# Separate instruction orders for the first image's slot on the GpSimd, Scalar, Vector and Tensor engines of a software-pipelined dynamic convolution

A Trainium2 kernel in raw Bass, reviewed for correctness before it was run.

## The reference

~~~python
import numpy as np
import jax
import jax.numpy as jnp
def _softmax(x, axis=-1):
    return jax.nn.softmax(x, axis=axis)
def _gelu(x):
    return jax.nn.gelu(x, approximate=True)
def _silu(x):
    return jax.nn.silu(x)
def _sigmoid(x):
    return jax.nn.sigmoid(x)
def _layernorm(x, axis=-1, eps=1e-5):
    m = jnp.mean(x, axis=axis, keepdims=True)
    v = jnp.var(x, axis=axis, keepdims=True)
    return (x - m) / jnp.sqrt(v + eps)
def _scatter_add(tgt, idx, src, axis=0):
    return tgt.at[idx].add(src)
def _segment_sum(src, seg, n):
    return jax.ops.segment_sum(src, seg, n)
kernel_name = 'mk_conv_preact_d1_conv_nchw128_4cbdc0'
def setup_inputs(seed: int = 0):
    np.random.seed(seed)
    _w = jnp.asarray
    def _rec_inputs():
        import jax
        import jax.numpy as jnp
        _gk = jax.random.key(seed)
        x = -9.26e-05 + 0.9999 * jax.random.normal(jax.random.fold_in(_gk, 1), (32, 128, 96, 96), jnp.float32)
        return x
    x = _rec_inputs()
    def _L0_conv_setup():
        import jax, jax.numpy as jnp
        import numpy as np
        from jax import lax
        K = 3
        PAD = (K - 1) // 2
        def _conv1x1(x, w, b):
            return jnp.einsum('nchw,oc->nohw', x, w) + b[None, :, None, None]
        key = jax.random.key(seed)
        ks = jax.random.split(key, 8)
        N, C, H, W = (32, 128, 96, 96)
        m = 4
        Cm = C // m
        planes = 128
        x = jax.random.normal(ks[0], (N, C, H, W), jnp.float32)
        w1 = jax.random.normal(ks[1], (Cm, C), jnp.float32) * 0.05
        b1 = jax.random.normal(ks[2], (Cm,), jnp.float32) * 0.05
        wk = jax.random.normal(ks[3], (Cm,), jnp.float32) * 0.05
        bk = jax.random.normal(ks[4], (Cm,), jnp.float32) * 0.05
        b_adap = jax.random.normal(ks[5], (Cm,), jnp.float32) * 0.05
        w_fuse = jax.random.normal(ks[6], (planes, Cm), jnp.float32) * 0.05
        b_fuse = jax.random.normal(ks[7], (planes,), jnp.float32) * 0.05
        return {'x': x, 'w1': w1, 'b1': b1, 'wk': wk, 'bk': bk, 'b_adap': b_adap, 'w_fuse': w_fuse, 'b_fuse': b_fuse}
    _L0_conv_all = _L0_conv_setup()
    _L0_conv_in = {k: v for k, v in _L0_conv_all.items() if k in ('w1', 'b1', 'wk', 'bk', 'b_adap', 'w_fuse', 'b_fuse', )}
    del _L0_conv_all
    return {
        "x": x,
        "L0_conv_w1": _L0_conv_in["w1"],
        "L0_conv_b1": _L0_conv_in["b1"],
        "L0_conv_wk": _L0_conv_in["wk"],
        "L0_conv_bk": _L0_conv_in["bk"],
        "L0_conv_b_adap": _L0_conv_in["b_adap"],
        "L0_conv_w_fuse": _L0_conv_in["w_fuse"],
        "L0_conv_b_fuse": _L0_conv_in["b_fuse"],
    }
def reference(x, L0_conv_w1, L0_conv_b1, L0_conv_wk, L0_conv_bk, L0_conv_b_adap, L0_conv_w_fuse, L0_conv_b_fuse):
    import jax
    import jax.numpy as jnp
    def _L0_conv_ref(x, w1, b1, wk, bk, b_adap, w_fuse, b_fuse):
        import jax, jax.numpy as jnp
        import numpy as np
        from jax import lax
        K = 3
        PAD = (K - 1) // 2
        def _conv1x1(x, w, b):
            return jnp.einsum('nchw,oc->nohw', x, w) + b[None, :, None, None]
        N, C, H, W = x.shape
        Cm = w1.shape[0]
        f = jax.nn.relu(_conv1x1(x, w1, b1))
        pooled = x.reshape(N, C, K, H // K, K, W // K).max(axis=(3, 5))
        g = jax.nn.relu(_conv1x1(pooled, w1, b1))
        W_dyn = wk[None, None, :, None, None] * g[:, :, None, :, :] + bk[None, None, :, None, None]
        y = lax.conv_general_dilated(f.reshape(1, N * Cm, H, W), W_dyn.reshape(N * Cm, Cm, K, K), window_strides=(1, 1), padding=((PAD, PAD), (PAD, PAD)), dimension_numbers=('NCHW', 'OIHW', 'NCHW'), feature_group_count=N).reshape(N, Cm, H, W) + b_adap[None, :, None, None]
        return _conv1x1(y, w_fuse, b_fuse)
    def _gn(v, G=32, eps=1e-5):
        B_, C_, H_, W_ = v.shape
        g = v.reshape(B_, G, C_ // G, H_, W_)
        m = jnp.mean(g, axis=(2, 3, 4), keepdims=True)
        s = jnp.var(g, axis=(2, 3, 4), keepdims=True)
        return ((g - m) / jnp.sqrt(s + eps)).reshape(v.shape)
    def _ln_c(v, eps=1e-6):
        m = jnp.mean(v, axis=1, keepdims=True)
        s = jnp.var(v, axis=1, keepdims=True)
        return (v - m) / jnp.sqrt(s + eps)
    def _ln_t(v, eps=1e-5):
        m = jnp.mean(v, axis=-1, keepdims=True)
        s = jnp.var(v, axis=-1, keepdims=True)
        return (v - m) / jnp.sqrt(s + eps)
    def _to_tokens(v):
        B_, C_, H_, W_ = v.shape
        return v.reshape(B_, C_, H_ * W_).transpose(0, 2, 1)
    def _from_tokens(t, like):
        B_, C_, H_, W_ = like.shape
        return t.transpose(0, 2, 1).reshape(B_, C_, H_, W_)
    x = x + _L0_conv_ref(_gn(x), L0_conv_w1, L0_conv_b1, L0_conv_wk, L0_conv_bk, L0_conv_b_adap, L0_conv_w_fuse, L0_conv_b_fuse)
    return x
_drawn_inputs = setup_inputs
def setup_inputs(seed=0):
    import zlib
    import numpy as np
    out = dict(_drawn_inputs(seed))
    spreads = {}
    factors = {'L0_conv_b_adap': 3.937}
    for name, (base, spread) in spreads.items():
        noise = np.random.default_rng([zlib.crc32(name.encode()), seed]).standard_normal(out[name].shape)
        drawn = base * np.exp(spread * noise) if base else spread * noise
        out[name] = jnp.asarray(drawn.astype(out[name].dtype))
    for name, factor in factors.items():
        out[name] = (out[name] * factor).astype(out[name].dtype)
    return out
~~~

## The kernel before

This version passed the check below.

~~~python
import numpy as np
import concourse.bass as bass
from concourse import mybir
from contextlib import ExitStack
N, C, HGT, WID = 32, 128, 96, 96
PIX = HGT * WID
CM = 32
P = 128
GROUP = C // 32
EPS = 1e-5
TAPS = 9
CHUNKS = P // CM
CROWS = HGT // CHUNKS
CPIX = CROWS * WID
FROWS, FW = CROWS + 2, WID + 2
THIRDS = 3
TPIX = PIX // THIRDS
BLK = HGT // 3
AUNITS = [(0, 5), (5, 4), (9, 4), (13, 4), (17, 4), (21, 5)]
NA = len(AUNITS)
BROWS = 4
NB = CROWS // BROWS
BPIX = BROWS * WID
BANK = 512
CU = 2 * BANK
NC = PIX // CU
NX = 4
SETS = P // 32
HEAD, REST = 0, 1
SLOTS = 4
LAST, TSLOT = 2, 3
POOL_ADDS = (4, 7)
def dve_adds(u):
    return u - sum(v < u for v in POOL_ADDS)
def conv_kernel(nc, x_d, w1_d, vec_d, wf_d, const_d, out_d):
    f32, f32r, bf16 = mybir.dt.float32, mybir.dt.float32r, mybir.dt.bfloat16
    ALU, ACT, AX = mybir.AluOpType, mybir.ActivationFunctionType, mybir.AxisListType
    ctx = ExitStack()
    with ctx:
        def sb(name, shape, dt=f32):
            return ctx.enter_context(nc.sbuf_tensor(name, shape, dt))
        def sem(name):
            return ctx.enter_context(nc.semaphore(name))
        x_sb = sb("x_sb", [P, NX, PIX])
        f_sb = sb("f_sb", [P, FROWS, FW])
        fields = [sb(f"fields{i}", [P, CPIX], f32r) for i in range(2)]
        heads = [sb(f"heads{i}", [P, BPIX], f32r) for i in range(2)]
        z_sb = sb("z_sb", [P, 2, BANK])
        squares = sb("squares", [P, TPIX // 2], bf16)
        pairs = sb("pairs", [P, TPIX // 2])
        tapw = [[sb(f"tapw{i}{h}", [P, CHUNKS * P], f32r) for h in range(2)] for i in range(2)]
        w1_sb = sb("w1_sb", [P, P])
        w1_fold = sb("w1_fold", [P, 2, P])
        wf_sb = sb("wf_sb", [P, CHUNKS, P])
        tapsel = sb("tapsel", [P, P])
        const_sb = sb("const_sb", [P, 2 * P + 6])
        group_avg = const_sb[:, 0:P]
        slotmask = const_sb[:, P:2 * P]
        restmask = const_sb[:, 2 * P:2 * P + 1]
        minus_half = const_sb[:, 2 * P + 1:2 * P + 2]
        badap_mask = const_sb[:, 2 * P + 2:2 * P + 3]
        one_half_more = const_sb[:, 2 * P + 3:2 * P + 4]
        per_pixel = const_sb[:, 2 * P + 4:2 * P + 5]
        vec_sb = sb("vec_sb", [P, 5])
        b1, wk, bk, badap, bfuse = (vec_sb[:, i:i + 1] for i in range(5))
        tapcols = sb("tapcols", [P, 3, 32])
        zbias = sb("zbias", [P, 1])
        badap0 = sb("badap0", [P, 1])
        stats = sb("stats", [P, 2, THIRDS, 3])
        pooled = sb("pooled", [P, 2, TAPS + 1])
        fbias = sb("fbias", [P, 2])
        gates = sb("gates", [P, 2, TAPS])
        warm = sb("warm", [P, 1])
        sm = sb("sm", [P, 24])
        var_eps = sb("var_eps", [P, 1])
        ab_ps = [ctx.enter_context(nc.psum_tensor(f"ab_ps{i}", [P, BANK], f32)) for i in range(3)]
        c_ps = [ctx.enter_context(nc.psum_tensor(f"c_ps{i}", [P, 2, BANK], f32)) for i in range(2)]
        small_ps = ctx.enter_context(nc.psum_tensor("small_ps", [P, BANK], f32))
        mean_ps, var_ps = small_ps[:, 0:1], small_ps[:, 1:2]
        gate_ps = small_ps[:, 2:2 + TAPS + 1]
        zb_ps = small_ps[:, 16:17]
        w_loaded = sem("w_loaded")
        warm_zeroed = sem("warm_zeroed")
        wf_zeroed = sem("wf_zeroed")
        wf_loaded = sem("wf_loaded")
        tapcols_zeroed = sem("tapcols_zeroed")
        ready_dve = sem("ready_dve")
        ready_pool = sem("ready_pool")
        zb_summed = sem("zb_summed")
        x_loaded = [[sem(f"x_loaded{b}{t}") for t in range(THIRDS)] for b in range(NX)]
        x_stored = [[sem(f"x_stored{b}{t}") for t in range(THIRDS)] for b in range(NX)]
        pairs_ready = sem("pairs_ready")
        squared = sem("squared")
        summed = sem("summed")
        maxed = sem("maxed")
        pool_step = sem("pool_step")
        mean_own = sem("mean_own")
        mean_summed = sem("mean_summed")
        mean_ready = sem("mean_ready")
        spread_own = sem("spread_own")
        var_summed = sem("var_summed")
        var_ready = sem("var_ready")
        fold_ready = sem("fold_ready")
        gates_summed = sem("gates_summed")
        fbias_ready = sem("fbias_ready")
        gates_ready = sem("gates_ready")
        tapsel_ready = sem("tapsel_ready")
        tapw_summed = sem("tapw_summed")
        tapw_head = sem("tapw_head")
        tapw_rest = sem("tapw_rest")
        ab_summed = sem("ab_summed")
        f_ready = sem("f_ready")
        edges_zeroed = sem("edges_zeroed")
        head_ready = sem("head_ready")
        fields_ready = sem("fields_ready")
        c_summed = sem("c_summed")
        c_added = sem("c_added")
        c_copied = sem("c_copied")
        c_pool_added = sem("c_pool_added")
        class Img:
            def __init__(self, it, k):
                self.it, self.k = it, k
                self.buf, self.par = k % NX, k % 2
            def __add__(self, d):
                return Img(self.it, self.k + d)
            def n(self, per, more):
                if isinstance(self.it, int):
                    return (NX * self.it + self.k) * per + more
                assert self.k * per + more > 0
                return self.it * (NX * per) + (self.k * per + more)
            def use(self, more):
                if isinstance(self.it, int):
                    return 16 * (self.it + self.k // NX + more)
                assert self.k // NX + more > 0
                return self.it * 16 + 16 * (self.k // NX + more)
            def dram(self, ap, t):
                if isinstance(self.it, int):
                    return ap[NX * self.it + self.k, :, t * TPIX:(t + 1) * TPIX]
                return ap[bass.ds(self.it * NX + self.k, 1), :, t * TPIX:(t + 1) * TPIX].rearrange(
                    "o c w -> (o c) w")
        def wait(eng, s, value):
            if not isinstance(value, int) or value > 0:
                eng.wait_ge(s, value)
        def xt(img, t):
            return x_sb[:, img.buf, t * TPIX:(t + 1) * TPIX]
        def run_slots(eng, slot, first=2):
            trips = (N - 4) // NX
            for s in range(-2, first):
                slot(Img(0, s), s)
            with eng.Fori(0, trips) as it:
                for j in range(first, first + NX):
                    slot(Img(it, j), None)
            for s in range(first + trips * NX, N + 1):
                slot(Img(0, s), s)
        def has(s, d):
            return s is None or 0 <= s + d < N
        block = ctx.enter_context(nc.Block())
        @block.sync
        def _(sp):
            def load(img, t):
                wait(sp, x_stored[img.buf][t], img.use(0))
                sp.dma_start(xt(img, t), img.dram(x_d, t)).then_inc(x_loaded[img.buf][t], 16)
            for n in range(2):
                for t in range(THIRDS):
                    load(Img(0, n), t)
                if n == 0:
                    sp.dma_start(const_sb[:], const_d).then_inc(w_loaded, 16)
                    sp.dma_start(vec_sb[:], vec_d).then_inc(w_loaded, 16)
                    sp.dma_start(w1_sb[:], w1_d).then_inc(w_loaded, 16)
                    sp.wait_ge(wf_zeroed, 1)
                    for q in range(CHUNKS):
                        sp.dma_start(wf_sb[q * CM:(q + 1) * CM, q, :], wf_d).then_inc(wf_loaded, 16)
            def slot(img, s):
                if has(s, 3) and (s is None or s > -2):
                    for t in range(THIRDS):
                        load(img + 3, t)
            run_slots(sp, slot, first=1)
            for img in range(N - NX, N):
                for t in range(THIRDS):
                    sp.wait_ge(x_stored[img % NX][t], 16 * (img // NX + 1))
        @block.gpsimd
        def _(pool):
            nc.gpsimd.memset(f_sb[:], 0.0).then_inc(ready_pool, 1)
            def pair(img, t):
                third = xt(img, t)
                wait(pool, x_loaded[img.buf][t], img.use(1))
                wait(pool, summed, img.n(THIRDS, t))
                nc.gpsimd.tensor_tensor(pairs[:], third[:, 0:TPIX // 2], third[:, TPIX // 2:TPIX],
                                        ALU.add).then_inc(pairs_ready, 1)
            STEPS = 15
            def then(ins, img, k):
                ins.then_inc(pool_step, 1)
                pool.wait_ge(pool_step, img.n(STEPS, k))
            def fold_means(img):
                st = stats[:, img.par]
                wait(pool, squared, img.n(6, 6))
                wait(pool, summed, img.n(THIRDS, THIRDS))
                then(nc.gpsimd.tensor_tensor(sm[:, 0:3], st[:, 0, :], st[:, 1, :], ALU.add), img, 1)
                then(nc.gpsimd.tensor_tensor(sm[:, 20:23], sm[:, 0:3], st[:, 2, :], ALU.add), img, 2)
                nc.gpsimd.tensor_tensor(sm[:, 4:5], sm[:, 20:21], per_pixel, ALU.mult).then_inc(mean_own, 1)
                then(nc.gpsimd.tensor_tensor(sm[:, 3:4], sm[:, 21:22], sm[:, 22:23], ALU.add), img, 3)
                pool.wait_ge(mean_own, img.n(1, 1))
                then(nc.gpsimd.tensor_tensor(sm[:, 5:6], sm[:, 3:4], per_pixel, ALU.mult), img, 4)
                then(nc.gpsimd.tensor_tensor(sm[:, 6:7], sm[:, 4:5], x_sb[:, img.buf, 0:1], ALU.subtract),
                     img, 5)
                then(nc.gpsimd.tensor_tensor(sm[:, 7:8], sm[:, 6:7], sm[:, 6:7], ALU.mult), img, 6)
                then(nc.gpsimd.tensor_tensor(sm[:, 8:9], sm[:, 5:6], sm[:, 7:8], ALU.subtract), img, 7)
            def fold_spread(img):
                pool.wait_ge(mean_ready, img.n(1, 1))
                then(nc.gpsimd.tensor_tensor(sm[:, 9:10], sm[:, 4:5], pooled[:, img.par, TAPS:TAPS + 1],
                                             ALU.subtract), img, 8)
                then(nc.gpsimd.tensor_tensor(sm[:, 10:11], sm[:, 9:10], sm[:, 9:10], ALU.mult), img, 9)
                nc.gpsimd.tensor_tensor(sm[:, 11:12], sm[:, 8:9], sm[:, 10:11], ALU.add
                                        ).then_inc(spread_own, 1)
            def fold_weights(img):
                pool.wait_ge(var_ready, img.n(1, 1))
                v, r0, rstd = var_eps[:], sm[:, 12:13], sm[:, 16:17]
                then(nc.gpsimd.tensor_tensor(r0, v, minus_half, ALU.pow), img, 10)
                then(nc.gpsimd.tensor_tensor(sm[:, 17:18], v, minus_half, ALU.mult), img, 11)
                then(nc.gpsimd.tensor_tensor(sm[:, 13:14], r0, r0, ALU.mult), img, 12)
                then(nc.gpsimd.tensor_tensor(sm[:, 14:15], sm[:, 13:14], sm[:, 17:18], ALU.mult), img, 13)
                then(nc.gpsimd.tensor_tensor(sm[:, 15:16], sm[:, 14:15], one_half_more, ALU.add), img, 14)
                then(nc.gpsimd.tensor_tensor(rstd, r0, sm[:, 15:16], ALU.mult), img, 15)
                wait(pool, ab_summed, (img + -2).n(NA + NB, NA))
                nc.gpsimd.tensor_tensor(w1_fold[:, img.par, :], w1_sb[:], rstd.to_broadcast([P, P]),
                                        ALU.mult).then_inc(fold_ready, 1)
            def place_gates(img):
                wait(pool, gates_ready, img.n(1, 1))
                wait(pool, tapw_summed, img.n(1, 0))
                g = gates[:, img.par, :]
                sel = tapsel[:, :].rearrange("p (c j r) -> p c j r", c=SETS, j=SLOTS)
                msk = slotmask.rearrange("p (c j r) -> p c j r", c=SETS, j=SLOTS)
                rows = 2 * CHUNKS
                nc.gpsimd.tensor_tensor(sel[:, :, 0:LAST, :], msk[:, :, 0:LAST, :],
                                        g[:, 0:TAPS - 1].rearrange("p (c j r) -> p c j r", c=SETS, r=1
                                                                   ).to_broadcast([P, SETS, LAST, rows]),
                                        ALU.mult).then_inc(tapsel_ready, 1)
                nc.gpsimd.tensor_tensor(sel[:, :, LAST, :], msk[:, :, LAST, :],
                                        g[:, TAPS - 1:TAPS].rearrange("p (c r) -> p c r", c=1
                                                                      ).to_broadcast([P, SETS, rows]),
                                        ALU.mult).then_inc(tapsel_ready, 1)
            def pool_add(img, k):
                u = POOL_ADDS[k]
                wait(pool, c_copied, img.n(len(POOL_ADDS), k + 1))
                part = x_sb[:, img.buf, u * CU:(u + 1) * CU].rearrange("p (b w) -> p b w", b=2)
                nc.gpsimd.tensor_tensor(part, z_sb[:], part, ALU.add).then_inc(c_pool_added, 1)
            def slot(img, s):
                done, fold, later = img + -1, img + 1, img + 2
                if s == -1:
                    pair(fold, 2)
                    pool.wait_ge(w_loaded, 48)
                    nc.gpsimd.tensor_tensor(badap0[:], badap, badap_mask, ALU.mult).then_inc(ready_pool, 1)
                    fold_means(fold)
                    fold_spread(fold)
                    fold_weights(fold)
                    nc.gpsimd.tensor_copy(tapsel[:], slotmask).then_inc(ready_pool, 1)
                    pool.wait_ge(ready_pool, 3)
                    pair(later, 0)
                    pair(later, 1)
                    return
                if has(s, 0):
                    place_gates(img)
                if has(s, 1):
                    pair(fold, 2)
                    fold_means(fold)
                if has(s, 2):
                    pair(later, 0)
                if has(s, 1):
                    fold_spread(fold)
                if has(s, -1):
                    pool_add(done, 0)
                if has(s, 1):
                    fold_weights(fold)
                if has(s, 2):
                    pair(later, 1)
                if has(s, -1):
                    pool_add(done, 1)
            run_slots(pool, slot)
        @block.scalar
        def _(act):
            act.wait_ge(warm_zeroed, 1)
            nc.scalar.activation(warm[:], warm[:], ACT.Square)
            def square(img, t, h):
                if h == 0:
                    wait(act, x_loaded[img.buf][t], img.use(1))
                wait(act, squared, img.n(2 * THIRDS, 2 * t + h))
                half = xt(img, t)[:, h * (TPIX // 2):(h + 1) * (TPIX // 2)]
                nc.scalar.activation(squares[:], half, ACT.Square, bias=x_sb[:, img.buf, 0:1], scale=-1.0,
                                     accum_out=stats[:, img.par, t, 1 + h:2 + h]).then_inc(squared, 1)
            def total(img, t):
                act.wait_ge(pairs_ready, img.n(THIRDS, t + 1))
                nc.scalar.activation(pairs[:], pairs[:], ACT.Copy,
                                     accum_out=stats[:, img.par, t, 0:1]).then_inc(summed, 1)
            def take_f(img, u):
                r, n = AUNITS[u]
                if u == 0:
                    act.wait_ge(fbias_ready, img.n(1, 1))
                act.wait_ge(ab_summed, img.n(NA + NB, u + 1))
                nc.scalar.activation(f_sb[:, r:r + n, 1:1 + WID],
                                     ab_ps[u % 3][:, 0:n * WID].rearrange("p (r w) -> p r w", w=WID),
                                     ACT.Relu, bias=fbias[:, img.par:img.par + 1]).then_inc(f_ready, 1)
            def head(img, u):
                act.wait_ge(ab_summed, img.n(NA + NB, NA + u + 1))
                wait(act, fields_ready, img.n(NB, u - 1))
                nc.scalar.activation(heads[u % 2][:], ab_ps[(NA + u) % 3][:, 0:BPIX],
                                     ACT.Copy).then_inc(head_ready, 1)
            def copy_c(img, k):
                u = POOL_ADDS[k]
                act.wait_ge(c_summed, img.n(NC, u + 1))
                wait(act, c_pool_added, img.n(len(POOL_ADDS), k))
                nc.scalar.activation(z_sb[:], c_ps[(img.k + u) % 2][:], ACT.Identity,
                                     bias=zbias[:]).then_inc(c_copied, 1)
            def store(img, t):
                u = NC // THIRDS * (t + 1)
                if u > dve_adds(u):
                    wait(act, c_pool_added, img.n(len(POOL_ADDS), u - dve_adds(u)))
                wait(act, c_added, img.n(dve_adds(NC), dve_adds(u)))
                act.dma_start(img.dram(out_d, t), xt(img, t)).then_inc(x_stored[img.buf][t], 16)
            def tap_head(img):
                act.wait_ge(tapw_summed, img.n(1, 1))
                nc.scalar.activation(tapw[img.par][HEAD][:], small_ps[:], ACT.Copy).then_inc(tapw_head, 1)
            def slot(img, s):
                done, later = img + -1, img + 2
                def takes(us):
                    if has(s, 0):
                        for u in us:
                            take_f(img, u)
                def heads_of(u):
                    if has(s, 0):
                        head(img, u)
                def squares_of(t, h):
                    if has(s, 1 if t == 2 else 2):
                        square(img + 1 if t == 2 else later, t, h)
                def totals(t):
                    if has(s, 1 if t == 2 else 2):
                        total(img + 1 if t == 2 else later, t)
                def copies(k):
                    if has(s, -1):
                        copy_c(done, k)
                def stores(t):
                    if has(s, -1):
                        store(done, t)
                if s == -1:
                    squares_of(2, 0)
                    squares_of(2, 1)
                    totals(2)
                    for t in (0, 1):
                        squares_of(t, 0)
                        squares_of(t, 1)
                    return
                if s == 0:
                    act.wait_ge(ready_dve, 3)
                    act.wait_ge(ready_pool, 1)
                    takes([0, 1])
                    total(img + 1, 0)
                    squares_of(2, 0)
                    takes([2, 3])
                    squares_of(2, 1)
                    takes([4, 5])
                    total(img + 1, 1)
                    tap_head(img)
                    heads_of(0)
                    totals(2)
                else:
                    takes([0])
                    squares_of(2, 0)
                    takes([1])
                    squares_of(2, 1)
                    takes([2, 3])
                    totals(2)
                    takes([4, 5])
                    stores(0)
                    if has(s, 0):
                        tap_head(img)
                    heads_of(0)
                    copies(0)
                squares_of(0, 0)
                heads_of(1)
                squares_of(0, 1)
                heads_of(2)
                stores(1)
                totals(0)
                heads_of(3)
                squares_of(1, 0)
                copies(1)
                heads_of(4)
                squares_of(1, 1)
                heads_of(5)
                stores(2)
                totals(1)
            run_slots(act, slot)
        @block.vector
        def _(dve):
            nc.vector.memset(warm[:], 0.0).then_inc(warm_zeroed, 1)
            nc.vector.memset(wf_sb[:], 0.0).then_inc(wf_zeroed, 1)
            nc.vector.memset(tapcols[:], 0.0).then_inc(tapcols_zeroed, 1)
            for bank in ab_ps:
                last = nc.vector.memset(bank[:], 0.0)
            last.then_inc(ready_dve, 1)
            def weights():
                dve.wait_ge(w_loaded, 48)
                dve.wait_ge(tapcols_zeroed, 1)
                cols = tapcols[:, :, :].rearrange("p j (l q h) -> p j l q h", l=SLOTS, q=CHUNKS)
                for j in range(3):
                    for q in range(CHUNKS):
                        rows = slice(q * CM, (q + 1) * CM)
                        nc.vector.tensor_copy(cols[rows, j, j, q, :], vec_sb[rows, 1:2].to_broadcast([CM, 2]))
                        last = nc.vector.tensor_copy(cols[rows, j, TSLOT, q, :],
                                                     vec_sb[rows, 2:3].to_broadcast([CM, 2]))
                last.then_inc(ready_dve, 1)
                dve.wait_ge(zb_summed, 1)
                nc.vector.tensor_tensor(zbias[:], zb_ps, bfuse, ALU.add).then_inc(ready_dve, 1)
                dve.wait_ge(ready_dve, 3)
            def block_max(img, k):
                t, a = k // 3, k % 3
                if a == 0:
                    wait(dve, x_loaded[img.buf][t], img.use(1))
                if k == 0:
                    wait(dve, gates_summed, img.n(1, -1))
                blocks = xt(img, t).rearrange("p (h a w) -> p h a w", h=BLK, a=3)
                nc.vector.tensor_reduce(pooled[:, img.par, k:k + 1], blocks[:, :, a, :],
                                        AX.XY, ALU.max).then_inc(maxed, 1)
            def zero_edge(img, first):
                dve.wait_ge(f_ready, img.n(NA, 1 if first else NA))
                edge = f_sb[0:CM, 0, 1:1 + WID] if first else f_sb[P - CM:P, FROWS - 1, 1:1 + WID]
                nc.vector.memset(edge, 0.0).then_inc(edges_zeroed, 1)
            def take_mean(img):
                dve.wait_ge(mean_summed, img.n(1, 1))
                nc.vector.tensor_copy(pooled[:, img.par, TAPS:TAPS + 1], mean_ps).then_inc(mean_ready, 1)
            def take_var(img):
                dve.wait_ge(var_summed, img.n(1, 1))
                nc.vector.tensor_scalar(var_eps[:], var_ps, EPS, None, ALU.add).then_inc(var_ready, 1)
            def take_gates(img):
                bias = fbias[:, img.par:img.par + 1]
                dve.wait_ge(gates_summed, img.n(1, 1))
                nc.vector.scalar_tensor_tensor(bias, gate_ps[:, TAPS:TAPS + 1], -1.0, b1, ALU.mult,
                                               ALU.add).then_inc(fbias_ready, 1)
                dve.wait_ge(fbias_ready, img.n(1, 1))
                wait(dve, tapsel_ready, (img + -2).n(2, 2))
                nc.vector.tensor_scalar(gates[:, img.par, :], gate_ps[:, 0:TAPS], bias, 0.0, ALU.add,
                                        ALU.max).then_inc(gates_ready, 1)
            def tap_rest(img):
                dve.wait_ge(tapw_head, img.n(1, 1))
                nc.vector.tensor_tensor(tapw[img.par][REST][:], small_ps[:], tapw[img.par][HEAD][:],
                                        ALU.subtract).then_inc(tapw_rest, 1)
            def split(img, u):
                dve.wait_ge(head_ready, img.n(NB, u + 1))
                nc.vector.scalar_tensor_tensor(fields[img.par][:, u * BPIX:(u + 1) * BPIX], heads[u % 2][:],
                                               restmask, ab_ps[(NA + u) % 3][:, 0:BPIX], ALU.mult,
                                               ALU.add).then_inc(fields_ready, 1)
            def add(img, u):
                dve.wait_ge(c_summed, img.n(NC, u + 1))
                part = x_sb[:, img.buf, u * CU:(u + 1) * CU].rearrange("p (b w) -> p b w", b=2)
                nc.vector.scalar_tensor_tensor(part, c_ps[(img.k + u) % 2][:], zbias[:], part, ALU.add,
                                               ALU.add).then_inc(c_added, 1)
            def slot(img, s):
                done, later = img + -1, img + 2
                def adds(us):
                    if has(s, -1):
                        for u in us:
                            add(done, u)
                def splits(u):
                    if has(s, 0):
                        split(img, u)
                def maxima(ks):
                    for k in ks:
                        if has(s, 1 if k >= 6 else 2):
                            block_max(img + 1 if k >= 6 else later, k)
                if s == -1:
                    maxima([6, 7, 8])
                    weights()
                    take_mean(img + 1)
                    take_var(img + 1)
                    maxima([0, 1])
                    take_gates(img + 1)
                    maxima([2, 3, 4, 5])
                    return
                adds([0])
                if has(s, 0):
                    zero_edge(img, True)
                maxima([6])
                adds([1, 2])
                maxima([7])
                adds([3])
                maxima([8])
                if has(s, 0):
                    tap_rest(img)
                    zero_edge(img, False)
                splits(0)
                if has(s, 1):
                    take_mean(img + 1)
                maxima([0])
                splits(1)
                adds([5])
                maxima([1])
                if has(s, 1):
                    take_var(img + 1)
                splits(2)
                adds([6])
                maxima([2])
                splits(3)
                maxima([3])
                if has(s, 1):
                    take_gates(img + 1)
                splits(4)
                adds([8])
                maxima([4])
                splits(5)
                maxima([5])
            run_slots(dve, slot)
        @block.tensor
        def _(pe):
            def bias_product():
                pe.wait_ge(wf_loaded, 16 * CHUNKS)
                pe.wait_ge(ready_pool, 2)
                nc.tensor.matmul(zb_ps, wf_sb[:, 0, :], badap0[:], start=True, stop=True
                                 ).then_inc(zb_summed, 1)
                pe.wait_ge(ready_dve, 3)
            def unit_free(img, u):
                if u >= 3 and u - 3 < NA:
                    pe.wait_ge(f_ready, img.n(NA, u - 2))
                elif u >= 3:
                    pe.wait_ge(fields_ready, img.n(NB, u - 2 - NA))
                else:
                    wait(pe, fields_ready, img.n(NB, u - 2))
            def conv_a(img, u):
                r, n = AUNITS[u]
                if u == 0:
                    pe.wait_ge(fold_ready, img.n(1, 1))
                unit_free(img, u)
                for q in range(CHUNKS):
                    lo, hi = max(CROWS * q + r - 1, 0), min(CROWS * q + r - 1 + n, HGT)
                    at = (lo - (CROWS * q + r - 1)) * WID
                    last = nc.tensor.matmul(ab_ps[u % 3][q * CM:(q + 1) * CM, at:at + (hi - lo) * WID],
                                            w1_fold[:, img.par, 0:CM], x_sb[:, img.buf, lo * WID:hi * WID],
                                            start=True, stop=True)
                last.then_inc(ab_summed, 1)
            def taps_b(img, u):
                unit_free(img, NA + u)
                pe.wait_ge(f_ready, img.n(NA, min(u + 2, NA)))
                if u == 0:
                    pe.wait_ge(edges_zeroed, img.n(2, 1))
                if u == NB - 1:
                    pe.wait_ge(edges_zeroed, img.n(2, 2))
                for j in range(3):
                    for c in range(SETS):
                        kh, kw = (2 * c + j) // 3, (2 * c + j) % 3
                        rows, first = BROWS, 0
                        if j == LAST:
                            kh, kw, rows, first = 2, 2, 1, c
                        at = BROWS * u + first + kh
                        last = nc.tensor.matmul(
                            ab_ps[(NA + u) % 3][32 * c:32 * c + 32, first * WID:(first + rows) * WID],
                            tapcols[:, j, :], f_sb[:, at:at + rows, kw:kw + WID],
                            start=(j == 0), stop=(j == LAST))
                last.then_inc(ab_summed, 1)
            def conv_c(img, u):
                if u == 0:
                    pe.wait_ge(fields_ready, img.n(NB, NB))
                    pe.wait_ge(tapw_rest, img.n(1, 1))
                if u - 2 in POOL_ADDS:
                    pe.wait_ge(c_copied, img.n(len(POOL_ADDS), POOL_ADDS.index(u - 2) + 1))
                elif u >= 2:
                    pe.wait_ge(c_added, img.n(dve_adds(NC), dve_adds(u - 1)))
                elif NC + u - 2 in POOL_ADDS:
                    wait(pe, c_copied, img.n(len(POOL_ADDS), 0))
                else:
                    wait(pe, c_added, img.n(dve_adds(NC), u - 1))
                for h in range(2):
                    a = u * CU + h * BANK
                    while a < u * CU + (h + 1) * BANK:
                        q = a // CPIX
                        b = min((q + 1) * CPIX, u * CU + (h + 1) * BANK)
                        o = a - u * CU - h * BANK
                        for part in (HEAD, REST):
                            last = nc.tensor.matmul(c_ps[(img.k + u) % 2][:, h, o:o + b - a],
                                                    tapw[img.par][part][:, q * P:(q + 1) * P],
                                                    fields[img.par][:, a - q * CPIX:b - q * CPIX],
                                                    start=(part == HEAD), stop=(part == REST))
                        a = b
                last.then_inc(c_summed, 1)
            def sum_mean(img):
                pe.wait_ge(mean_own, img.n(1, 1))
                wait(pe, gates_ready, img.n(1, 0))
                wait(pe, tapw_rest, img.n(1, 0))
                nc.tensor.matmul(mean_ps, group_avg, sm[:, 4:5], start=True, stop=True
                                 ).then_inc(mean_summed, 1)
            def sum_var(img):
                pe.wait_ge(spread_own, img.n(1, 1))
                nc.tensor.matmul(var_ps, group_avg, sm[:, 11:12], start=True, stop=True
                                 ).then_inc(var_summed, 1)
            def sum_gates(img):
                pe.wait_ge(fold_ready, img.n(1, 1))
                pe.wait_ge(maxed, img.n(THIRDS, THIRDS))
                nc.tensor.matmul(gate_ps, w1_fold[:, img.par, :], pooled[:, img.par, :], start=True,
                                 stop=True).then_inc(gates_summed, 1)
            def sum_tapw(img):
                pe.wait_ge(tapsel_ready, img.n(2, 2))
                nc.tensor.matmul(small_ps[:], tapsel[:], wf_sb[:, :, :].rearrange("p q o -> p (q o)"),
                                 start=True, stop=True).then_inc(tapw_summed, 1)
            def slot(img, s):
                done = img + -1
                def a(u):
                    if has(s, 0):
                        conv_a(img, u)
                def b(u):
                    if has(s, 0):
                        taps_b(img, u)
                def c(u):
                    if has(s, -1):
                        conv_c(done, u)
                if s == -1:
                    bias_product()
                a(0)
                a(1)
                c(0)
                a(2)
                c(1)
                a(3)
                c(2)
                a(4)
                c(3)
                a(5)
                if has(s, 0):
                    sum_tapw(img)
                b(0)
                c(4)
                if has(s, 1):
                    sum_mean(img + 1)
                b(1)
                c(5)
                b(2)
                if has(s, 1):
                    sum_var(img + 1)
                c(6)
                b(3)
                c(7)
                if has(s, 1):
                    sum_gates(img + 1)
                b(4)
                c(8)
                b(5)
            run_slots(pe, slot)
def constants():
    k = np.arange(P)
    out = np.zeros((P, 2 * P + 6), np.float32)
    out[:, 0:P] = (k[:, None] // GROUP == k[None, :] // GROUP) / GROUP
    for c in range(SETS):
        for j in range(SLOTS):
            for q in range(CHUNKS):
                at = P + 32 * c + 8 * j + 2 * q
                out[q * CM:(q + 1) * CM, at:at + 2] = 1.0
    out[:, 2 * P] = -(k % 2)
    out[:, 2 * P + 1] = -0.5
    out[:, 2 * P + 2] = k < CM
    out[:, 2 * P + 3] = 1.5
    out[:, 2 * P + 4:] = 1.0 / PIX
    return out
def kernel(x, L0_conv_w1, L0_conv_b1, L0_conv_wk, L0_conv_bk, L0_conv_b_adap, L0_conv_w_fuse,
           L0_conv_b_fuse):
    import concourse.bacc as _bacc
    from concourse.bass_utils import run_bass_kernel_spmd as _run
    rep = [np.tile(np.asarray(v), CHUNKS) for v in (L0_conv_b1, L0_conv_wk, L0_conv_bk, L0_conv_b_adap)]
    arrays = {
        "x_in": np.ascontiguousarray(x).reshape(N, C, PIX),
        "w1_in": np.ascontiguousarray(np.tile(np.asarray(L0_conv_w1).T, (1, CHUNKS))),
        "vec_in": np.ascontiguousarray(np.stack([*rep, np.asarray(L0_conv_b_fuse)], axis=1)),
        "wf_in": np.ascontiguousarray(np.asarray(L0_conv_w_fuse).T),
        "const_in": constants(),
    }
    nc = _bacc.Bacc("TRN2", target_bir_lowering=False, num_devices=1)
    aps = [nc.dram_tensor(n, a.shape, mybir.dt.from_np(a.dtype), kind="ExternalInput").ap()
           for n, a in arrays.items()]
    out = nc.dram_tensor("x_out", (N, C, PIX), mybir.dt.float32, kind="ExternalOutput").ap()
    conv_kernel(nc, *aps, out)
    r = _run(nc, [arrays], core_ids=[0])
    return r.results[0]["x_out"].reshape(N, C, HGT, WID)
~~~

## The change

In slot 0 there is no finished image to add, copy or store, so the order tuned for the steady state fits it badly. The change gives that slot its own order on four engines. Image 0's convolution units run as early as they can, on GpSimd the statistics of image 1 follow with no unrelated work between their stages, and the first two thirds of image 2 fill what remains. All other slots keep their previous order, and every helper with its semaphore arithmetic is reused unchanged.

~~~diff
--- before.py
+++ after.py
@@ -259,8 +259,16 @@
                     pair(later, 1)
                     return
                 if has(s, 0):
                     place_gates(img)
+                if s == 0:
+                    pair(fold, 2)
+                    fold_means(fold)
+                    fold_spread(fold)
+                    fold_weights(fold)
+                    pair(later, 0)
+                    pair(later, 1)
+                    return
                 if has(s, 1):
                     pair(fold, 2)
                     fold_means(fold)
                 if has(s, 2):
@@ -352,29 +360,38 @@
                     act.wait_ge(ready_dve, 3)
                     act.wait_ge(ready_pool, 1)
                     takes([0, 1])
                     total(img + 1, 0)
+                    takes([2, 3])
                     squares_of(2, 0)
-                    takes([2, 3])
+                    takes([4])
+                    total(img + 1, 1)
+                    takes([5])
+                    tap_head(img)
                     squares_of(2, 1)
-                    takes([4, 5])
-                    total(img + 1, 1)
-                    tap_head(img)
                     heads_of(0)
                     totals(2)
-                else:
-                    takes([0])
-                    squares_of(2, 0)
-                    takes([1])
-                    squares_of(2, 1)
-                    takes([2, 3])
-                    totals(2)
-                    takes([4, 5])
-                    stores(0)
-                    if has(s, 0):
-                        tap_head(img)
-                    heads_of(0)
-                    copies(0)
+                    for u in range(1, NB):
+                        heads_of(u)
+                        if u in (2, 3):
+                            squares_of(0, u - 2)
+                    totals(0)
+                    squares_of(1, 0)
+                    squares_of(1, 1)
+                    totals(1)
+                    return
+                takes([0])
+                squares_of(2, 0)
+                takes([1])
+                squares_of(2, 1)
+                takes([2, 3])
+                totals(2)
+                takes([4, 5])
+                stores(0)
+                if has(s, 0):
+                    tap_head(img)
+                heads_of(0)
+                copies(0)
                 squares_of(0, 0)
                 heads_of(1)
                 squares_of(0, 1)
                 heads_of(2)
@@ -473,8 +490,23 @@
                     take_var(img + 1)
                     maxima([0, 1])
                     take_gates(img + 1)
                     maxima([2, 3, 4, 5])
+                    return
+                if s == 0:
+                    zero_edge(img, True)
+                    maxima([6, 7, 8])
+                    tap_rest(img)
+                    zero_edge(img, False)
+                    for u in range(4):
+                        splits(u)
+                        maxima([u])
+                    take_mean(img + 1)
+                    splits(4)
+                    take_var(img + 1)
+                    splits(5)
+                    take_gates(img + 1)
+                    maxima([4, 5])
                     return
                 adds([0])
                 if has(s, 0):
                     zero_edge(img, True)
@@ -610,8 +642,20 @@
                     if has(s, -1):
                         conv_c(done, u)
                 if s == -1:
                     bias_product()
+                if s == 0:
+                    for u in range(NA):
+                        a(u)
+                    sum_tapw(img)
+                    for u in range(4):
+                        b(u)
+                    sum_mean(img + 1)
+                    b(4)
+                    sum_var(img + 1)
+                    b(5)
+                    sum_gates(img + 1)
+                    return
                 a(0)
                 a(1)
                 c(0)
                 a(2)
~~~

## The check

The check is the build for the chip, then a run in the instruction-level simulator with its race detector on. The run must end, and the outputs must be finite and agree with the reference within bounds. The ways it can end:

A. it passes
B. a data race: two accesses to the same memory (SBUF, PSUM or DRAM) that nothing orders, a PSUM bank conflict among them
C. a semaphore race: a wait that different increments can meet, or an increment or clear that is not ordered with a wait and can change what the wait sees
D. deadlock or hang: instructions wait on each other for ever, whether the build finds the cycle, the simulator stops, or the run times out
E. NaN or inf turns up in an output or on the way
F. wrong values: finite, but they differ from the reference by more than the check allows
G. a read of memory that was never written or still holds another tile's data, or an access out of bounds
H. the build refuses the kernel: no space, an operand or instruction that the hardware rules do not allow, or a check of the builder such as low-precision accumulation
I. the chip stops the program with an error

## The review, before the run

**Scope.** The loop passes `s=None`, so `if s == 0` is taken only in the peeled slot. In the Scalar code the former `else` body is dedented behind a `return`. Slot -2 therefore still runs its squares and totals of image 0, and slots 1 and up are unchanged.

**Work conserved in slot 0.**
- Scalar: six takes, `tap_head`, six heads, squares (1,2,0..1), (2,0,0..1), (2,1,0..1), and totals (1,0), (1,1), (1,2), (2,0), (2,1).
- Vector: two edges, maxima 6–8 of image 1 and 0–5 of image 2, `tap_rest`, six splits, and take mean, var and gates.
- Tensor: six `a`, `sum_tapw`, six `b`, and three sums.
- GpSimd: `place_gates`, three pairs, and all 15 pool steps.

The dropped calls were no-ops, since `has(0, -1)` is false. Every counter leaves slot 0 at its old value.

**Deadlock, the largest risk.**
- `pair(1,1)` needs summed 4, which is `total(1,0)`, placed after takes 0 and 1. Those need only `a(0)`, `a(1)` and `fbias_ready` 1 from slot -1.
- `place_gates(0)` follows, so `sum_tapw` gets tapsel_ready 2 and `tap_head` can run after take 5.
- `pair(1,2)` needs summed 5, which is `total(1,1)`, placed after take 4. `total(1,2)` follows head 0.
- `fold_means(1)` needs squared 12 and summed 6. Both are issued before head 1.
- `b(3)` needs fields_ready 1 and does not depend on `sum_mean`. `take_mean` comes after split 3, which needs head 3 and `b(3)`. Both are ahead of or independent of the mean.
- `b(4)` and head 4 follow `sum_mean`. `sum_var` needs `fold_spread`, hence `take_mean`, which is already earlier on Vector.
- `b(5)` needs fields_ready 3 and edges_zeroed 2. Split 5 follows `take_var`, and head 5 follows `b(5)`.
- `sum_gates` needs fold_ready 2, reached from `take_var`. The ab_summed wait in `fold_weights(1)` has value -6 and is skipped.
- `total(2,0)` follows head 5 and needs `pair(2,0)`, which needs only summed 6 after `fold_weights(1)`. `pair(2,1)` then needs summed 7. There is no cycle.

**PSUM.**
- `small_ps` is one bank. Its order is gates read → `gates_ready` → tapsel → `sum_tapw` → head → `tapw_head` → rest → `tapw_rest` → `sum_mean`.
- Then `mean_ready` → `spread_own` → `sum_var` → `var_ready` → `fold_ready` → `sum_gates`. Each Vector read precedes the next Tensor write to that bank.
- The three `ab_ps` banks keep `unit_free`. `b(0..2)` wait f_ready 4, 5, 6, and `b(3..5)` wait fields_ready 1, 2, 3.
- Image 1's `a(0)` waits fields_ready 4.

**Buffers reused on one engine.**
- `squares` is rewritten only after its own `squared` wait, and the sequence of squares is unchanged.
- `pairs` alternates through `summed` and `pairs_ready`.
- `heads[u % 2]` waits fields_ready u-1.
- `stats` parity 0 is rewritten for image 2 after `fbias_ready` 1, which lies past `fold_means(0)`.
- `pooled` parity 0 is rewritten after `gates_summed` 1.
- `var_eps` is rewritten only after var_summed 2, which lies past GpSimd's reads for image 0.
- `sm` keeps its step waits, and moving `pair(2,0)` touches none of them.

**f_sb.** The top edge is zeroed after f_ready 1 and the bottom edge after 6. `b(0)` and `b(5)` wait for them. `b(4)` stops at row 21 and row 25 is read only by `b(5)`.

**Least trusted place.** `pe.wait_ge(maxed, img.n(THIRDS, THIRDS))` waits for 6 at image 1, while Vector increments nine times per image. It does not itself cover maxima 6–8. They are covered because `take_var(1)` comes later on Vector and its `var_ready` leads to `fold_ready`. The new order keeps maxima 6–8 before `take_var`, so the cover holds.

**Loads.** Images 2 and 3 go into fresh buffers with no store to wait for, so the early squares and maxima have their data. Shapes, dtypes and numerics are untouched.

Chances: A 93%, B 2.5%, C 1%, D 2%, E 0.3%, F 0.6%, G 0.3%, H 0.2%, I 0.1%.

Forecast: A.

## The result

The version passed the check.

## An earlier try

An earlier version of this change deadlocked:

~~~text
DeadlockException: Deadlock detected!
simulate(): machine quiescent with 10 timeline(s) still parked — deadlock:
  core 0 I-1847: parked on SemWait { wait: SyncWait { sync_type: semaphore, id: 138, ant_name: Some("mean_summed"), wait_mode: sem_ge_imm, wait_value: Some(3), wait_reg: None }, receive_overhead_ns: 7 }
  core 0 I-1849: parked on DeviceAcquire { device: Engine { engine: DVE, component: WAIT_STAGE }, role: OTHER, parts: DeviceParts { mask: 65535, mode: 0 } }
  core 0 I-2545: parked on SemWait { wait: SyncWait { sync_type: semaphore, id: 137, ant_name: Some("mean_own"), wait_mode: sem_ge_imm, wait_value: Some(3), wait_reg: None }, receive_overhead_ns: 12 }
  core 0 I-295: parked on SemWait { wait: SyncWait { sync_type: semaphore, id: 134, ant_name: Some("summed"), wait_mode: sem_ge_imm, wait_value: Some(9), wait_reg: None }, receive_overhead_ns: 35 }
  core 0 I-297: parked on DeviceAcquire { device: Engine { engine: Pool, component: WAIT_STAGE }, role: OTHER, parts: DeviceParts { mask: 65535, mode: 0 } }
  core 0 I-299: parked on DeviceAcquire { device: Engine { engine: Pool, component: WAIT_STAGE }, role: OTHER, parts: DeviceParts { mask: 65535, mode: 0 } }
[cut]
~~~

From that version to this one:

~~~diff
--- before.py
+++ after.py
@@ -266,9 +266,8 @@
                     fold_spread(fold)
                     fold_weights(fold)
                     pair(later, 0)
+                    pair(later, 1)
                     return
-                if s == 1:
-                    pair(fold, 1)
                 if has(s, 1):
                     pair(fold, 2)
                     fold_means(fold)
@@ -371,41 +370,13 @@
                     squares_of(2, 1)
                     heads_of(0)
                     totals(2)
-                    heads_of(1)
-                    heads_of(2)
-                    squares_of(0, 0)
-                    heads_of(3)
-                    squares_of(0, 1)
-                    heads_of(4)
-                    heads_of(5)
+                    for u in range(1, NB):
+                        heads_of(u)
+                        if u in (2, 3):
+                            squares_of(0, u - 2)
+                    totals(0)
                     squares_of(1, 0)
                     squares_of(1, 1)
-                    return
-                if s == 1:
-                    takes([0, 1, 2, 3])
-                    total(img + 1, 0)
-                    squares_of(2, 0)
-                    takes([4, 5])
-                    stores(0)
-                    tap_head(img)
-                    total(img + 1, 1)
-                    heads_of(0)
-                    copies(0)
-                    squares_of(2, 1)
-                    heads_of(1)
-                    totals(2)
-                    heads_of(2)
-                    stores(1)
-                    squares_of(0, 0)
-                    squares_of(0, 1)
-                    heads_of(3)
-                    copies(1)
-                    totals(0)
-                    heads_of(4)
-                    squares_of(1, 0)
-                    squares_of(1, 1)
-                    heads_of(5)
-                    stores(2)
                     totals(1)
                     return
                 takes([0])
~~~

## Which parts matter

Each of these was run through the same check:

- the change without its part at lines 263 to 263 (from `if has(s, 1):`) of the kernel before: passed the check
- the change without its part at lines 356 to 376 (from `squares_of(2, 0)`) of the kernel before: deadlocked ("DeadlockException: Deadlock detected! / simulate(): machine quiescent with 33 timeline(s) still parked — deadlock: /   core 0 I-1809: parked on SemWait { wait: SyncWait { sync_type: semaphore, id: 154, ant_name: Some("head_ready"), wait_mode: sem_ge_imm, wait_value: Some(4), wait_reg: None }, receive_overhead_ns: 7 }")
- the change without its part at lines 477 to 477 (from `return`) of the kernel before: passed the check

## Why

**What had to hold.** The change moves work on four in-order engines, while every counter leaves slot 0 at its old value. The real risk is an engine waiting on something queued behind its own later work. Two deadlocks shown here are of that kind.

**Late pairs and late heads.** In the new GpSimd slot 0, `pair(later, 0)` stands after `fold_spread(fold)` and `fold_weights(fold)`. In the new Vector slot 0, `take_mean(img + 1)` stands after split 3, and `take_var(img + 1)` after split 4. So `pairs_ready` 7 for `total(2,0)` cannot come before split 4, hence not before head 4. The new Scalar order has `totals(0)` after the loop `for u in range(1, NB):`, so all heads are issued first and the chain ends.

**The run without the Scalar part shows the slip.**
- The old Scalar tail reads `heads_of(2)`, `stores(1)`, `totals(0)`, `heads_of(3)`, so `total(2,0)` stands before head 3.
- On Vector, split 3 stands before `take_mean(img + 1)`.
- On GpSimd, `fold_spread` stands before `pair(later, 0)`.
- Scalar at `total(2,0)` waits for GpSimd's pair. GpSimd waits in `fold_spread` for `mean_ready` 2. Vector waits in split 3 for head 3, which Scalar holds behind `total(2,0)`.

The tool's `head_ready` with `wait_value: Some(4)` is that split: six increments per image make 4 image 0, unit 3. Leaving out the GpSimd part passed. There `pair(later, 0)` stands before `fold_spread`. Leaving out the Vector part also passed.

**The last third's total.** `sum_mean` needs `mean_own`, which `fold_means` gives only after `total` of third 2.
- In slot 0, Tensor places `sum_mean(img + 1)` after `b(3)` and before `b(4)`. Scalar's `totals(2)` stands after head 0 and before head 1, so the mean needs no later head.
- `b(3)` needs `f_ready` 5 and `fields_ready` 1, the latter from split 0. `b(4)` needs 2 and `b(5)` needs 3, and Vector issues those splits before `take_mean`.

The earlier try broke this rule in slot 1. Its Scalar order was `heads_of(1)` and then `totals(2)`. Tensor, untouched between the two versions, has `sum_mean(img + 1)` before `b(1)`. Head 1 waits for `b(1)`, which stands behind `sum_mean(2)`. That waits for `mean_own` 3, so for GpSimd's `fold_means(2)`, which waits for `summed` 9. That is `total(2,2)`, behind head 1. The tool lists `mean_own` 3, `summed` 9 and `mean_summed` 3. Scalar's own wait is not in the printed part, so that link is read from the code. In the passing version slot 1 uses the shared order, where `totals(2)` stands before `takes([4, 5])` and every head.

**One bank for small products.** `small_ps` passes from `sum_tapw` to `tap_head` to `tap_rest`. `sum_mean` then waits `tapw_rest`, `sum_var` waits `spread_own`, which follows `mean_ready`, and `sum_gates` waits `fold_ready`, which follows `var_ready`. Each read is finished before the next write.

**Pooled maxima.** `pe.wait_ge(maxed, img.n(THIRDS, THIRDS))` asks for 6 for image 1, while image 0 alone gives 9. Image 1's maxima are covered because `maxima([6, 7, 8])` stands before `take_var` on Vector, whose `var_ready` leads to `fold_ready`. Moving them behind `take_gates` would leave `sum_gates` uncovered (not run).

**Not settled.** Leaving out the Tensor part, or Scalar and GpSimd together, was not run. No timing is shown, so whether the new orders save time is open.

## On a chip

The pass leaves open how the chip's engines overlap where order rests on one engine's program order, chiefly image 1's maxima, which reach `sum_gates` through later Vector instructions such as `take_var` and not through the `maxed` count; this rests on the code. The Trainium skill, "VectorE: DVE Perf Modes", says the drain between Vector operations is not a data-visibility fence. No chip run and no timing is shown.

## The review in hindsight

The forecast was right. The deciding step was the deadlock trace, above all "`total(2,0)` follows head 5 and needs `pair(2,0)`, which needs only summed 6 after `fold_weights(1)`", together with "Both are issued before head 1" for the inputs of `fold_means(1)`. The run without the Scalar part shows that, with the new orders on the other engines, `total(2,0)` cannot stand before head 3. The earlier try shows the like for the total of third 2 and head 1, but in slot 1, where `sum_mean` stands before `b(1)`.

One step was terse: "Both are ahead of or independent of the mean" rests, for `b(3)`, on the fields_ready 1 given just before it, but names nothing for head 3. Writing out that `total(2,0)` must stand after head 4 would have shown how little slack the new GpSimd and Vector orders leave.

The review was also right to distrust the `maxed` wait and to close it through `take_var`, `var_ready` and `fold_ready`.

## What to carry to other kernels

When a pipelined slot is reordered on several in-order engines, counts that match do not rule out deadlock: for every wait, follow the producer back through what stands ahead of it on its own engine. Check the orders as a set, since here the new GpSimd, Vector and Tensor orders deadlocked with the old Scalar order, while leaving out the GpSimd or the Vector part alone passed. The input of a reduction must not stand, on the engine that makes it, behind work that another engine releases only after the reduction.
